# A change to a kernel

A Trainium2 kernel in raw Bass. Each change is traced through the code before it is run; then its result is given, and at the end why.

## The inputs

From the reference program:

~~~python
kernel_name = 'mk_flamingo_gated_d2_seqx_r8_8a2b3d'
~~~

The reference program's inputs, by name, type and shape:

~~~text
x: float32 [16, 64, 256]
ctx_1024: float32 [16, 64, 128]
mask_BxS2_bf1: bool [16, 64]
g_xattn: float32 [2]
g_ffn: float32 [2]
L0_xattn_Wq: float32 [256, 256]
L0_xattn_bq: float32 [256]
L0_xattn_Wk: float32 [128, 256]
L0_xattn_bk: float32 [256]
L0_xattn_Wv: float32 [128, 256]
L0_xattn_bv: float32 [256]
L0_xattn_Wkv_dca: float32 [128, 512]
L0_xattn_bkv_dca: float32 [512]
L0_xattn_qn_w: float32 [16]
L0_xattn_qn_b: float32 [16]
L0_xattn_kn_w: float32 [16]
L0_xattn_kn_b: float32 [16]
L0_xattn_kn_dca_w: float32 [16]
L0_xattn_kn_dca_b: float32 [16]
L0_xattn_Wo: float32 [256, 256]
L0_xattn_bo: float32 [256]
L0_ffn_gate_w: float32 [16, 256]
L0_ffn_Wg: float32 [16, 256, 64]
L0_ffn_Wu: float32 [16, 256, 64]
L0_ffn_Wd: float32 [16, 64, 256]
L0_ffn_sWg: float32 [256, 64]
L0_ffn_sWu: float32 [256, 64]
L0_ffn_sWd: float32 [64, 256]
L0_ffn_shared_gate_w: float32 [256, 1]
L1_xattn_Wq: float32 [256, 2048]
L1_xattn_Wk: float32 [128, 1024]
L1_xattn_Wv: float32 [128, 1024]
L1_xattn_Wo: float32 [2048, 256]
L1_ffn_lut: float32 [16]
L1_ffn_gate_idx: int32 [688, 256]
L1_ffn_up_idx: int32 [688, 256]
L1_ffn_down_idx: int32 [256, 688]
~~~

## The kernel

This version passes the check below. Parts that the changes do not touch are left out, as marked.

~~~python
from contextlib import ExitStack
import numpy as np
import concourse.bass as bass
from concourse import mybir
ALU = mybir.AluOpType
ACT = mybir.ActivationFunctionType
F32 = mybir.dt.float32
F32R = mybir.dt.float32r
BF16 = mybir.dt.bfloat16
I32 = mybir.dt.int32
U32 = mybir.dt.uint32
U8 = mybir.dt.uint8
AX = mybir.AxisListType.X
P = 128
B, S, D = 16, 64, 256
DV = 128
GROUPS = 4
TG = B * S // GROUPS
BG = TG // S
TILES = TG // P
DC = D // P
H0, HD0 = 16, 16
DCA = 16
MAIN = S - DCA
PARTS = ((0, MAIN), (MAIN, S))
PAIRS0 = 4
E, F, TOPK = 16, 64, 4
EC = E * F // P
NL = E + 2
H1, HD1, KV1 = 16, 128, 8
HALF = H1 // 2
PAIRS1 = HALF // 2
HG = H1 // GROUPS
INTER, LUT = 688, 16
FC = -(-INTER // P)
FLAST = INTER - (FC - 1) * P
IG = INTER // GROUPS
DG = D // GROUPS
ROUNDS = (DC * IG, DC * IG, FC * DG)
RMAX = max(ROUNDS)
MASKED = 1e30
NVEC = D + D
NVK = 2 * D
NCOL = 6
NWA = 2 * DC * D + 4 * D
NWC = DC * D + 2 * D
GB = 2 * DC * 4 * F + 2 * D
NWS = DC * 2 * F + D + DC * NL
GCW = HG * D + HG // 2 * 2 * DV + HG * D
NCONST = P + 2 + E
NSEL = (EC + 1) * P
class Signal:
    def __init__(self, sem, per_group):
        self.sem, self.per_group, self.n, self.base = sem, per_group, 0, 0
    def start_at(self, base):
        self.base = base
        return self.sem, base
    def up(self):
        self.n += 1
        return self.sem, 1
    def at(self, g, n):
        return self.sem, g * self.per_group + (n + self.base)
    def last(self, g):
        return self.at(g, self.n)
def build(nc, a):
    ctx = ExitStack()
    with ctx:
        def sb(name, shape, dt=F32):
            return ctx.enter_context(nc.sbuf_tensor(name, shape, dt))[:]
        def sem(name):
            return ctx.enter_context(nc.semaphore(name))
        def signals(phase, **per_group):
            return {k: Signal(sem(f"{phase}_{k}"), n) for k, n in per_group.items()}
        ps = ctx.enter_context(nc.psum_tensor("ps", [P, 8, 512], F32))[:]
# ... lines 75 to 103 left out
        with nc.sbuf_tensor("workA", [P, 13248], F32) as early, \
                nc.sbuf_tensor("workAr", [P, 4 * TG + 2 * DC * TG], F32R) as early_r:
            workA, workAr = early[:], early_r[:]
        wM_hi = sb("wM_hi", [P, H1, D], F32R)
        wM_lo = sb("wM_lo", [P, H1, D], F32R)
        wN_hi = sb("wN_hi", [P, H1, D], F32R)
        wN_lo = sb("wN_lo", [P, H1, D], F32R)
        work = sb("work", [P, 7800])
        workr = sb("workr", [P, 8 * TG + NSEL], F32R)
        def carver(pool):
            at = [0]
            def carve(n):
                at[0] += n
                assert at[0] <= pool.shape[1], at
                return pool[:, at[0] - n:at[0]]
            return carve
        def split_tokens(v):
            return v.rearrange("p c n -> p (c n)")
        def bc_last(v, n):
            return v.unsqueeze(2).broadcast_to([v.shape[0], v.shape[1], n])
        def bc_mid(v, n):
            return v.unsqueeze(1).broadcast_to([v.shape[0], n, v.shape[1]])
        def wA(w):
            kv = w[:, DC * D:DC * D + 4 * D].rearrange("p (j i n) -> p i j n", i=2, j=2)
            return (w[:, 0:DC * D].rearrange("p (c n) -> p c n", c=DC), kv[:, 0], kv[:, 1],
                    w[:, DC * D + 4 * D:NWA].rearrange("p (c n) -> p c n", c=DC))
        wA_hi, wA_lo = shared_r[:, 0:NWA], shared_r[:, NWA:2 * NWA]
        wq_hi, wkv_hi, wkvd_hi, wo_hi = wA(wA_hi)
        wq_lo, wkv_lo, wkvd_lo, wo_lo = wA(wA_lo)
        def wB(w):
            v, n = w.rearrange("p (g n) -> p g n", g=GROUPS), DC * 4 * F
            return (v[:, :, 0:n].rearrange("p g (c n) -> p g c n", c=DC),
                    v[:, :, n:2 * n].rearrange("p g (c n) -> p g c n", c=DC),
                    v[:, :, 2 * n:].rearrange("p g (k n) -> p g k n", k=2))
        eg_hi, eu_hi, ed_hi = wB(wB_hi)
        eg_lo, eu_lo, ed_lo = wB(wB_lo)
        def wS(w):
            n = DC * 2 * F
            return (w[:, 0:n].rearrange("p (c n) -> p c n", c=DC), w[0:F, n:n + D],
                    w[:, n + D:].rearrange("p (c n) -> p c n", c=DC))
        sgu_hi, sd_hi, wr_hi = wS(wS_hi)
        sgu_lo, sd_lo, wr_lo = wS(wS_lo)
        def wF(w):
            n = DC * FC * P
            return (w[:, 0:n].rearrange("p (c n) -> p c n", c=DC), w[:, n:2 * n].rearrange("p (c n) -> p c n", c=DC),
                    w[:, 2 * n:2 * n + FC * D].rearrange("p (c n) -> p c n", c=FC))
        fg_hi, fu_hi, fd_hi = wF(wB_hi)
        fg_lo, fu_lo, fd_lo = wF(wB_lo)
        waited = sem("waited")
        const_in, gates_in, x0_in, x_in, ctxT_in, vec_in, lut_in, mask_in = (
            sem(n) for n in ("const_in", "gates_in", "x0_in", "x_in", "ctxT_in", "vec_in", "lut_in", "mask_in"))
        wA1_in, wA2_in, wS_in, sel_in, setup_pool, setup_act, setup_dve, out_done = (
            sem(n) for n in ("wA1_in", "wA2_in", "wS_in", "sel_in", "setup_pool", "setup_act", "setup_dve", "out_done"))
        front = signals("front", stat=4, var_ready=1, rstd_ready=1, xn_ready=2, xT_done=1, hi_ready=1, lo_ready=1)
        A = signals("A", dve=4, act=1, ctx_hi=2, ctx_lo=2, kv_done=2, q_done=1, kv_ready=6, q_ready=1,
                    squared=1, grp_var=1, grp_guess=1, scaled=1, qT_done=2, kT_ready=2 * PAIRS0,
                    qx_ready=2, scores_done=2, maxed=4, shifted=4, exp_ready=2, summed=4, recip_ready=2,
                    probs_ready=4, pT_done=2, pT_ready=2, pv_done=1, an_ready=4, anT_done=1, an_hi=1, an_lo=1,
                    o_done=1, o_biased=1, x_done=1, prep_hi=1, prep_lo=1)
        centred, wA_hi_ready, wA_lo_ready = sem("centred"), sem("wA_hi_ready"), sem("wA_lo_ready")
        A_prep_in = sem("A_prep_in")
        CH = EC + 1
        Bp = signals("B", dve=12, logits_done=1, shifted=1, exp_ready=1, gate_ready=1, comb_ready=2,
                     combT_done=1, combT_hi=1, combT_lo=1, gu_done=CH, tanh_ready=CH, h1=CH, h2=CH, bc_done=CH,
                     h3=CH, h_hi=CH, h_lo=CH, out_done=1, x_done=TILES, join_done=4, join_hi=4, join_lo=4)
        B_prep_in = sem("B_prep_in")
        C = signals("C", mask_ready=2, ctx_masked=TILES, cx_hi=1, cx_lo=1, q_done=2 * PAIRS1, q_ready=2 * PAIRS1,
                    scores_done=4, maxed=4, shifted=4, exp_ready=4, summed=4, recip_ready=4, probs_ready=4,
                    pT_done=4, pT_hi=4, pT_lo=4, z_done=2 * BG, z_hi=2 * BG, z_lo=2 * BG, out_done=2, x_done=2,
                    bits=4 * 3, level1=8 * 3, chosen=3 * 3, dec_hi=3, dec_lo=3)
        C_nat_in, C_idx_in = sem("C_nat_in"), sem("C_idx_in")
        Dp = signals("D", gu_done=FC, tanh_ready=FC, h1=FC, h3=FC, h_hi=FC, h_lo=FC, out_done=1,
                     x_done=TILES)
        free_at_start = [s.start_at(n) for s, n in ((A["x_done"], 1), (Bp["x_done"], 1), (C["x_done"], 1),
                                                    (Dp["x_done"], 1), (Bp["h2"], 3), (Dp["h3"], 3))]
        def front_stats(dve, f, g):
            for t in range(TILES):
                nc.vector.bn_stats(stats[:, t, :], x[:, g * TILES + t, :]).then_inc(*front["stat"].up())
            for t in range(TILES):
                dve.wait_ge(*front["stat"].at(f, t + 1))
                dve.sem_inc(waited, 1)
                nc.vector.bn_aggr(mv[:, t, :], stats[:, t, :]).then_inc(*front["stat"].up())
            dve.wait_ge(*front["stat"].at(f, 4))
            nc.vector.tensor_scalar(ve, mv[:, :, 1], 1e-5, None, ALU.add).then_inc(*front["var_ready"].up())
        def front_norm(dve, f, g):
            dve.wait_ge(*front["rstd_ready"].at(f, 1))
            for t in range(TILES):
                nc.vector.tensor_scalar(xn[:, t, :], x[:, g * TILES + t, :], mv[:, t, 0:1], rstd[:, t:t + 1],
                                        ALU.subtract, ALU.mult).then_inc(*front["xn_ready"].up())
        def front_dve(dve, f, g):
            front_stats(dve, f, g)
            front_norm(dve, f, g)
        def front_pool(pool, f):
            pool.wait_ge(*front["var_ready"].at(f, 1))
            nc.gpsimd.tensor_tensor(rstd, ve, expo, ALU.pow).then_inc(*front["rstd_ready"].up())
        def turn(src, to):
            for c in range(DC):
                for t in range(TILES):
                    last = nc.tensor.transpose(ps[:, to, c * TG + t * P:c * TG + (t + 1) * P],
                                               src[:, t, c * P:(c + 1) * P], ident)
            return last
        def front_pe(pe, f, to):
            pe.wait_ge(*front["xn_ready"].at(f, TILES))
            turn(xn, to).then_inc(*front["xT_done"].up())
        def front_upper(act, f, to):
            act.wait_ge(*front["xT_done"].at(f, 1))
            nc.scalar.copy(split_tokens(xT_hi), ps[:, to, :]).then_inc(*front["hi_ready"].up())
        def front_lower(dve, f, to):
            dve.wait_ge(*front["hi_ready"].at(f, 1))
            nc.vector.tensor_tensor(split_tokens(xT_lo), ps[:, to, :], split_tokens(xT_hi).bitcast(F32),
                                    ALU.subtract).then_inc(*front["lo_ready"].up())
        def x_split(pe, f):
            pe.wait_ge(*front["hi_ready"].at(f, 1))
            pe.wait_ge(*front["lo_ready"].at(f, 1))
        def after(g):
            return (g + 1) % GROUPS
        def mm3(out, l_hi, l_lo, r_hi, r_lo, start, stop, loose=False):
            for i, (l, r) in enumerate(((l_hi, r_hi), (l_hi, r_lo), (l_lo, r_hi))):
                last = nc.tensor.matmul(out, l, r, start=start and i == 0, stop=stop and i == 2)
            return last
        take = carver(workA)
        qk = take(TILES * 2 * D)
        qk4 = qk.rearrange("p (t k n) -> p t k n", t=TILES, k=2)
        heads = qk.rearrange("p (h n) -> p h n", n=HD0)
        sq = take(TILES * 2 * D)
        probs = take(TILES * 1024).rearrange("p (t k n) -> p t k n", t=TILES, n=S)
        pT = take(TILES * 1024).rearrange("p (t k n) -> p t k n", t=TILES, n=P)
        vz = take(TILES * 8 * 2 * 32).rearrange("p (t k b n) -> p t k b n", t=TILES, k=8, b=2)
        vec, veck = take(NVEC), take(NVK)
        bq, bo, bkv = vec[:, 0:D], vec[:, D:2 * D], veck
        cols = take(NCOL)
        q_scale, q_shift = take(2), take(2)
        vnext = take(TILES * D).rearrange("p (t n) -> p t n", t=TILES)
        kx = take(DC * BG * PAIRS0 * S).rearrange("p (k a n) -> p k a n", a=PAIRS0, n=S)
        qx = take(2 * DC * TG).rearrange("p (k h n) -> p k h n", h=2, n=S)
        an = take(TILES * D).rearrange("p (t n) -> p t n", t=TILES)
        gsum, gssq, gvar, gln, guess, gsq, gfix, grs = (take(64) for _ in range(8))
        mxA, smA, rcA = (take(64).rearrange("p (t n) -> p t n", t=TILES) for _ in range(3))
        take_r = carver(workAr)
        ctxm = [take_r(TG).rearrange("p (b n) -> p b n", b=BG) for _ in range(4)]
        aT_hi, aT_lo = (take_r(DC * TG).rearrange("p (c n) -> p c n", c=DC) for _ in range(2))
        def ctx_rows(g, lo, hi):
            return ctx_T[:, bass.ds(g * TG, TG)].rearrange("p (b n) -> p b n", b=BG)[:, :, lo:hi]
        def pe_A_kv(pe, n):
            pe.wait_ge(*A["ctx_hi"].at(n, 2))
            pe.wait_ge(*A["ctx_lo"].at(n, 2))
            for t in range(TILES):
                m = [c.rearrange("p b n -> p (b n)")[:, t * P:(t + 1) * P] for c in ctxm]
                mm3(ps[:, 4 + t, :], m[0], m[1], wkv_hi, wkv_lo, True, False)
                mm3(ps[:, 4 + t, :], m[2], m[3], wkvd_hi, wkvd_lo, False, True).then_inc(*A["kv_done"].up())
        def pe_A_q(pe, n):
            x_split(pe, n)
            for t in range(TILES):
                for c in range(DC):
                    last = mm3(ps[:, 6, t * D:(t + 1) * D], xT_hi[:, c, t * P:(t + 1) * P],
                               xT_lo[:, c, t * P:(t + 1) * P], wq_hi[:, c, :], wq_lo[:, c, :], c == 0, c == DC - 1)
            last.then_inc(*A["q_done"].up())
# ... lines 261 to 278 left out
        def act_A_ctx(act, n):
            for i, (lo, hi) in enumerate(PARTS):
                nc.scalar.copy(ctxm[2 * i][:, :, lo:hi], ctx_rows(n, lo, hi)).then_inc(*A["ctx_hi"].up())
        def act_A_square(act, n):
            act.wait_ge(*A["kv_ready"].at(n, 4))
            act.wait_ge(*A["q_ready"].at(n, 1))
            nc.scalar.activation(sq, qk, ACT.Square).then_inc(*A["squared"].up())
        def act_A_guess(act, n):
            act.wait_ge(*A["grp_var"].at(n, 1))
            nc.scalar.activation(gln, gvar, ACT.Ln).then_inc(*A["act"].up())
            act.wait_ge(*A["act"].at(n, 1))
            nc.scalar.activation(guess, gln, ACT.Exp, scale=-0.5).then_inc(*A["grp_guess"].up())
        def act_A_qk(act, n):
            act.wait_ge(*A["qT_done"].at(n, 1))
            for h in range(2):
                nc.scalar.activation(qx[:, :, h, :], ps[:, 4, :].rearrange("p (k n) -> p k n", n=S), ACT.Identity,
                                     scale=q_scale[:, h:h + 1], bias=q_shift[:, h:h + 1]
                                     ).then_inc(*A["qx_ready"].up())
        def dve_A_ctx(dve, n):
            for i, (lo, hi) in enumerate(PARTS):
                dve.wait_ge(*A["ctx_hi"].at(n, i + 1))
                nc.vector.tensor_tensor(ctxm[2 * i + 1][:, :, lo:hi], ctx_rows(n, lo, hi),
                                        ctxm[2 * i][:, :, lo:hi].bitcast(F32), ALU.subtract
                                        ).then_inc(*A["ctx_lo"].up())
        def dve_A_kv(dve, n):
            for t in range(TILES):
                dve.wait_ge(*A["kv_done"].at(n, t + 1))
                nc.vector.tensor_tensor(qk4[:, t, 1, :], ps[:, 4 + t, 0:D], bkv[:, 0:D],
                                        ALU.add).then_inc(*A["kv_ready"].up())
                nc.vector.tensor_tensor(vnext[:, t, :], ps[:, 4 + t, D:2 * D], bkv[:, D:2 * D],
                                        ALU.add).then_inc(*A["kv_ready"].up())
        def dve_A_q(dve, n):
            dve.wait_ge(*A["q_done"].at(n, 1))
            nc.vector.tensor_tensor(qk4[:, :, 0, :], ps[:, 6, :].rearrange("p (t n) -> p t n", t=TILES),
                                    bc_mid(bq, TILES), ALU.add).then_inc(*A["q_ready"].up())
        def dve_A_var(dve, n):
            dve.wait_ge(*A["squared"].at(n, 1))
            nc.vector.tensor_reduce(gssq, sq.rearrange("p (h n) -> p h n", n=HD0), AX, ALU.add
                                    ).then_inc(*A["dve"].up())
            dve.wait_ge(*A["dve"].at(n, 1))
            nc.vector.tensor_scalar(gvar, gssq, 1.0 / HD0, 1e-6, ALU.mult, ALU.add).then_inc(*A["grp_var"].up())
# ... lines 320 to 330 left out
        def dve_A_values(dve, n):
            dve.wait_ge(*A["kv_ready"].at(n, 4))
            for b in range(2):
                r = slice(S * b, S * b + S)
                nc.vector.tensor_copy(vz[r, :, :, b, :], vnext[r].rearrange("p t (k n) -> p t k n", n=32)
                                      ).then_inc(*A["kv_ready"].up())
# ... lines 337 to 345 left out
        def pe_A_probs(pe, g, t):
            pe.wait_ge(*A["probs_ready"].at(g, 2 * t + 2))
            for k in range(8):
                last = nc.tensor.transpose(ps[:, 2 * t + k // 4, k % 4 * P:(k % 4 + 1) * P],
                                           probs[:, t, 2 * k:2 * k + 2, :].rearrange("p a b -> p (a b)"), ident)
            last.then_inc(*A["pT_done"].up())
# ... lines 352 to 360 left out
        def pe_A_turn_out(pe, g):
            pe.wait_ge(*A["an_ready"].at(g, 4))
            turn(an, 6).then_inc(*A["anT_done"].up())
# ... lines 364 to 371 left out
        def act_A_exp(act, g, t):
            act.wait_ge(*A["shifted"].at(g, 2 * t + 2))
            v = split_tokens(probs[:, t])
            nc.scalar.activation(v, v, ACT.Exp, scale=HD0 ** -0.5).then_inc(*A["exp_ready"].up())
        def act_A_probs(act, g, t):
            act.wait_ge(*A["pT_done"].at(g, t + 1))
            nc.scalar.copy(split_tokens(pT[:, t]), split_tokens(ps[:, 2 * t:2 * t + 2, :])
                           ).then_inc(*A["pT_ready"].up())
        def act_A_an(act, g):
            act.wait_ge(*A["pv_done"].at(g, 1))
            for b in range(2):
                for h in range(2):
                    src = ps[S * h:S * h + S, 6:8, :].rearrange("p t (k b h n) -> p (t k) b h n", b=2, h=2, n=HD0)
                    dst = an[S * b:S * b + S].rearrange("p t (k h n) -> p (t k) h n", k=8, h=2)
                    nc.scalar.copy(dst[:, :, h, :], src[:, :, b, h, :]).then_inc(*A["an_ready"].up())
        def act_A_upper(act, g):
            act.wait_ge(*A["anT_done"].at(g, 1))
            nc.scalar.copy(split_tokens(aT_hi), ps[:, 6, :]).then_inc(*A["an_hi"].up())
        def act_A_prep(act, g):
            act.wait_ge(A_prep_in, g * 16 + 16)
            nc.scalar.copy(wB_hi[:, bass.ds(g * GB, GB)], stage[:, 0:GB]).then_inc(*A["prep_hi"].up())
# ... lines 393 to 403 left out
        def dve_A_sum(dve, g, t):
            dve.wait_ge(*A["exp_ready"].at(g, t + 1))
            for i, (lo, hi) in enumerate(PARTS):
                nc.vector.tensor_reduce(smA[:, t, 16 * i:16 * i + 16], probs[:, t, :, lo:hi], AX,
                                        ALU.add).then_inc(*A["summed"].up())
            dve.wait_ge(*A["summed"].at(g, 2 * t + 2))
            nc.vector.reciprocal(rcA[:, t, :], smA[:, t, :]).then_inc(*A["recip_ready"].up())
        def dve_A_lower(dve, g):
            dve.wait_ge(*A["an_hi"].at(g, 1))
            nc.vector.tensor_tensor(split_tokens(aT_lo), ps[:, 6, :], split_tokens(aT_hi).bitcast(F32),
                                    ALU.subtract).then_inc(*A["an_lo"].up())
        def dve_A_add(dve, g):
# ... lines 416 to 420 left out
            nc.vector.scalar_tensor_tensor(out=xg, in0=an, scalar=tg[:, 0:1], in1=xg, op0=ALU.mult,
                                           op1=ALU.add).then_inc(*A["x_done"].up())
        def pool_A_scale(pool, g, t):
            pool.wait_ge(*A["recip_ready"].at(g, t + 1))
            for i, (lo, hi) in enumerate(PARTS):
                v = probs[:, t, :, lo:hi]
                nc.gpsimd.tensor_tensor(v, v, bc_last(rcA[:, t, 16 * i:16 * i + 16], hi - lo),
                                        ALU.mult).then_inc(*A["probs_ready"].up())
        def pool_A_prep(pool, g):
            pool.wait_ge(*A["prep_hi"].at(g, 1))
            nc.gpsimd.tensor_tensor(wB_lo[:, bass.ds(g * GB, GB)], stage[:, 0:GB],
                                    wB_hi[:, bass.ds(g * GB, GB)].bitcast(F32), ALU.subtract
                                    ).then_inc(*A["prep_lo"].up())
        def pe_A_start(pe):
            front_pe(pe, 0, 7)
            pe_A_kv(pe, 0)
            pe_A_q(pe, 0)
            front_pe(pe, 1, 7)
            pe_A_turn(pe, 0)
            for t in range(TILES):
                pe_A_scores(pe, 0, t)
        def pe_A(pe, g, more):
# ... lines 443 to 453 left out
            pe_A_probs(pe, g, 1)
            pe.wait_ge(*A["x_done"].at(g, 0))
            pe_A_values(pe, g, 1)
            if more:
                pe.wait_ge(*front["lo_ready"].at(g + 2, 1))
                pe_A_scores(pe, n, 0)
            pe_A_turn_out(pe, g)
# ... lines 461 to 519 left out
            dve_A_q(dve, 0)
            dve_A_values(dve, 0)
            dve.wait_ge(x_in, 16)
            front_dve(dve, 1, 1)
            dve_A_var(dve, 0)
            front_lower(dve, 1, 7)
            dve_A_scale(dve, 0)
            dve.wait_ge(lut_in, 16)
            lp = lut.rearrange("p (j b) -> p j b", b=2)
            nc.vector.tensor_tensor(lut_step, lp[:, :, 1], lp[:, :, 0], ALU.subtract).then_inc(setup_dve, 1)
            dve.wait_ge(mask_in, 32)
            nc.vector.tensor_copy(mask_n, mask_n8).then_inc(setup_dve, 1)
            nc.vector.memset(ones_row, 1.0).then_inc(setup_dve, 1)
            dve_A_k(dve, 0)
            dve.wait_ge(setup_act, 1)
            nc.vector.tensor_tensor(wS_lo, stage[:, GB:GB + NWS], wS_hi.bitcast(F32),
                                    ALU.subtract).then_inc(setup_dve, 1)
        def dve_A(dve, g, more):
            n = g + 1
            if more:
                dve_A_ctx(dve, n)
            dve_A_shift(dve, g, 0)
            if more:
                dve_A_kv(dve, n)
                dve_A_q(dve, n)
            dve_A_sum(dve, g, 0)
            if more:
                dve_A_var(dve, n)
            dve_A_shift(dve, g, 1)
            if more:
                front_stats(dve, g + 2, (g + 2) % GROUPS)
                dve_A_scale(dve, n)
            dve_A_sum(dve, g, 1)
            if more:
                front_norm(dve, g + 2, (g + 2) % GROUPS)
                dve_A_k(dve, n)
                front_lower(dve, g + 2, 1)
            dve_A_lower(dve, g)
            if more:
                dve_A_values(dve, n)
            dve_A_add(dve, g)
            dve.wait_ge(*A["x_done"].at(g, 1))
        def pool_A_start(pool):
            front_pool(pool, 0)
            front_pool(pool, 1)
        def pool_A(pool, g, more):
            pool_A_prep(pool, g)
            pool_A_scale(pool, g, 0)
            if more:
                front_pool(pool, g + 2)
            pool_A_scale(pool, g, 1)
        def sp_A(sp, g):
            sp.dma_start(stage[:, 0:GB], a["wB"][bass.ds(g, 1)].rearrange("o p n -> p (o n)")).then_inc(A_prep_in, 16)
            sp.wait_ge(A_prep_in, g * 16 + 16)
            sp.sem_inc(waited, 1)
            sp.wait_ge(*A["prep_lo"].at(g, 1))
            sp.sem_inc(waited, 1)
        take = carver(work)
        lgs = take(TILES * NL).rearrange("p (t n) -> p t n", t=TILES)
        m8, ixf = (take(TILES * 8).rearrange("p (t n) -> p t n", t=TILES) for _ in range(2))
        ix = take(TILES * 8).bitcast(U32).rearrange("p (t n) -> p t n", t=TILES)
        ex, chosen, wsel = (take(TILES * E).rearrange("p (t n) -> p t n", t=TILES) for _ in range(3))
        comb = take(TILES * (E + 1)).rearrange("p (t n) -> p t n", t=TILES)
        eq = take(TILES * E * TOPK).rearrange("p (t n k) -> p t n k", t=TILES, k=TOPK)
        wsum, wrec, whalf, sgate = (take(TILES) for _ in range(4))
        th, h1, h2, h3 = ([take(TG) for _ in range(3)] for _ in range(4))
        take_r = carver(workr)
        h_hi, h_lo = ([take_r(TG) for _ in range(3)] for _ in range(2))
        combT_hi, combT_lo = (take_r(TG)[0:E + 1] for _ in range(2))
        sel = take_r((EC + 1) * P)[0:E + 1].rearrange("p (k n) -> p k n", k=EC + 1)
        logits = ps[:, 0, 0:TILES * NL]
        combT = ps[0:E + 1, 6, TG:2 * TG]
        wqT, wkT = stage[:, 0:HG * D].rearrange("p (h n) -> p h n", h=HG), \
            stage[:, HG * D:HG * D + HG // 2 * DV].rearrange("p (h n) -> p h n", h=HG // 2)
        wvT = stage[:, HG * D + HG // 2 * DV:HG * D + HG * DV].rearrange("p (h n) -> p h n", h=HG // 2)
        wo1 = stage[:, HG * D + HG * DV:GCW].rearrange("p (h n) -> p h n", h=HG)
        JOIN = ((wM_hi, wM_lo), (wM_hi, wM_lo), (wN_hi, wN_lo), (wN_hi, wN_lo))
        def rows_B(k):
            return P if k < EC else F
        def gate_of(k):
            return ps[:, (3, 4, 1)[k % 3], 0:TG]
        def up_of(k):
            return ps[:, (3, 4, 1)[k % 3], TG:2 * TG]
        def up_B(k):
            return up_of(k) if k < EC else gate_of(k)[F:2 * F]
        def spread_of(k):
            return ps[:, (5, 2)[k % 2], 0:TG]
        def pe_B(pe, g):
            x_split(pe, 4 + g)
            for t in range(TILES):
                for c in range(DC):
                    last = mm3(logits[:, t * NL:(t + 1) * NL], xT_hi[:, c, t * P:(t + 1) * P],
                               xT_lo[:, c, t * P:(t + 1) * P], wr_hi[:, c, :], wr_lo[:, c, :], c == 0, c == DC - 1)
            last.then_inc(*Bp["logits_done"].up())
            def gate_up(k):
                pe.wait_ge(*Bp["h2"].at(g, k - 2))
                if k < EC:
                    col = slice(k % 2 * P, k % 2 * P + P)
                    for o, w_hi, w_lo in ((gate_of(k), eg_hi, eg_lo), (up_of(k), eu_hi, eu_lo)):
                        for c in range(DC):
                            last = mm3(o, w_hi[:, k // 2, c, col],
                                       w_lo[:, k // 2, c, col], xT_hi[:, c, :], xT_lo[:, c, :], c == 0, c == DC - 1)
                else:
                    for c in range(DC):
                        last = mm3(gate_of(k), sgu_hi[:, c, :], sgu_lo[:, c, :], xT_hi[:, c, :],
                                   xT_lo[:, c, :], c == 0, c == DC - 1)
                last.then_inc(*Bp["gu_done"].up())
            def spread(k):
                if k >= 2:
                    pe.wait_ge(*Bp["h3"].at(g, k - 1))
                o = spread_of(k)
                nc.tensor.matmul(o, sel[:, k, :], combT_hi, start=True, stop=False)
                nc.tensor.matmul(o, sel[:, k, :], combT_lo, start=False, stop=True).then_inc(*Bp["bc_done"].up())
            def down(k):
                pe.wait_ge(*Bp["h_hi"].at(g, k + 1))
                pe.wait_ge(*Bp["h_lo"].at(g, k + 1))
                n = rows_B(k)
                d_hi, d_lo = (ed_hi[:, k // 2, k % 2, :], ed_lo[:, k // 2, k % 2, :]) if k < EC else (sd_hi, sd_lo)
                for t in range(TILES):
                    last = mm3(ps[:, 6 + t, 0:D], h_hi[k % 3][0:n, t * P:(t + 1) * P],
                               h_lo[k % 3][0:n, t * P:(t + 1) * P], d_hi, d_lo, k == 0, k == EC)
                return last
            def join(r):
                if r == 0:
                    pe.wait_ge(B_prep_in, g * 16 + 16)
                    pe.wait_ge(*Bp["dve"].at(g, 1))
                if r:
                    pe.wait_ge(*Bp["join_lo"].at(g, r))
                for i in range(2):
                    h = 2 * (r % 2) + i
                    for c in range(DC) if r < 2 else ():
                        last = nc.tensor.matmul(ps[:, 0, i * D + c * DV:i * D + (c + 1) * DV],
                                                wqT[:, h, c * P:(c + 1) * P], wkT[:, h // 2, :], start=True, stop=True)
                    if r >= 2:
                        last = nc.tensor.matmul(ps[:, 0, i * D:(i + 1) * D], wvT[:, h // 2, :],
                                                wo1[:, h, :], start=True, stop=True)
                last.then_inc(*Bp["join_done"].up())
            gate_up(0)
            gate_up(1)
            join(0)
            gate_up(2)
            pe.wait_ge(*Bp["x_done"].at(g, 0))
            pe.wait_ge(*Bp["comb_ready"].at(g, 2))
            for t in range(TILES):
                last = nc.tensor.transpose(combT[:, t * P:(t + 1) * P], comb[:, t, :], ident)
            last.then_inc(*Bp["combT_done"].up())
            pe.wait_ge(*Bp["combT_hi"].at(g, 1))
            pe.wait_ge(*Bp["combT_lo"].at(g, 1))
            spread(0)
            spread(1)
            for k in range(3, EC + 1):
                gate_up(k)
                if k == EC:
                    pe.wait_ge(*Bp["join_lo"].at(g, 4))
                    front_pe(pe, 5 + g, 0)
                down(k - 3)
                spread(k - 1)
                if k in (3, 5, 7):
                    join(k // 2)
            down(EC - 2)
            spread(EC)
            down(EC - 1)
            down(EC).then_inc(*Bp["out_done"].up())
        def act_B(act, g):
            def tanh(k):
                act.wait_ge(*Bp["gu_done"].at(g, k + 1))
                n = rows_B(k)
                nc.scalar.activation(th[k % 3][0:n], gate_of(k)[0:n], ACT.Tanh,
                                     scale=0.5).then_inc(*Bp["tanh_ready"].up())
            def upper(k):
                act.wait_ge(*Bp["h3"].at(g, k + 1))
                n = rows_B(k)
                nc.scalar.copy(h_hi[k % 3][0:n], h3[k % 3][0:n]).then_inc(*Bp["h_hi"].up())
            def join(r):
                act.wait_ge(*Bp["join_done"].at(g, r + 1))
                w = JOIN[r][0][:, bass.ds(g * HG + 2 * (r % 2), 2), :]
                nc.scalar.copy(w, ps[:, 0, :].rearrange("p (h n) -> p h n", h=2)).then_inc(*Bp["join_hi"].up())
            tanh(0)
            act.wait_ge(*Bp["shifted"].at(g, 1))
            nc.scalar.activation(ex, ex, ACT.Exp).then_inc(*Bp["exp_ready"].up())
            nc.scalar.activation(sgate, lgs[:, :, E], ACT.Tanh, scale=0.5).then_inc(*Bp["gate_ready"].up())
            tanh(1)
            join(0)
            tanh(2)
            act.wait_ge(*Bp["combT_done"].at(g, 1))
            nc.scalar.copy(combT_hi, combT).then_inc(*Bp["combT_hi"].up())
            upper(0)
            for k in range(3, EC + 1):
                tanh(k)
                upper(k - 2)
                if k in (3, 5, 7):
                    join(k // 2)
            front_upper(act, 5 + g, 0)
            upper(EC - 1)
            upper(EC)
        def dve_B(dve, g):
            front_stats(dve, 5 + g, after(g))
            def gated(k):
                n = rows_B(k)
                dve.wait_ge(*Bp["tanh_ready"].at(g, k + 1))
                nc.vector.scalar_tensor_tensor(out=h1[k % 3][0:n], in0=th[k % 3][0:n], scalar=1.0,
                                               in1=gate_of(k)[0:n], op0=ALU.add,
                                               op1=ALU.mult).then_inc(*Bp["h1"].up())
                dve.wait_ge(*Bp["h1"].at(g, k + 1))
                nc.vector.tensor_tensor(h2[k % 3][0:n], h1[k % 3][0:n], up_B(k), ALU.mult).then_inc(*Bp["h2"].up())
            def weighted(k):
                n = rows_B(k)
                dve.wait_ge(*Bp["h2"].at(g, k + 1))
                dve.wait_ge(*Bp["bc_done"].at(g, k + 1))
                nc.vector.tensor_tensor(h3[k % 3][0:n], h2[k % 3][0:n], spread_of(k)[0:n],
                                        ALU.mult).then_inc(*Bp["h3"].up())
            def join(r):
                dve.wait_ge(*Bp["join_hi"].at(g, r + 1))
                hi, lo = (w[:, bass.ds(g * HG + 2 * (r % 2), 2), :] for w in JOIN[r])
                nc.vector.tensor_tensor(lo, ps[:, 0, :].rearrange("p (h n) -> p h n", h=2),
                                        hi.bitcast(F32), ALU.subtract).then_inc(*Bp["join_lo"].up())
            dve.wait_ge(*Bp["logits_done"].at(g, 1))
            nc.vector.tensor_copy(lgs, logits.rearrange("p (t n) -> p t n", t=TILES)
                                  ).then_inc(*Bp["dve"].up())
            dve.wait_ge(*Bp["dve"].last(g))
            dve.sem_inc(waited, 1)
            for t in range(TILES):
                nc.vector.max(m8[:, t, :], lgs[:, t, 0:E]).then_inc(*Bp["dve"].up())
            dve.wait_ge(*Bp["dve"].last(g))
            nc.vector.tensor_tensor(ex, lgs[:, :, 0:E], m8[:, :, 0:1].broadcast_to([P, TILES, E]),
                                    ALU.subtract).then_inc(*Bp["shifted"].up())
            for t in range(TILES):
                nc.vector.max_index(ix[:, t, :], m8[:, t, :], lgs[:, t, 0:E]).then_inc(*Bp["dve"].up())
            dve.wait_ge(*Bp["dve"].last(g))
            nc.vector.tensor_copy(ixf, ix).then_inc(*Bp["dve"].up())
            dve.wait_ge(*Bp["dve"].last(g))
            nc.vector.tensor_tensor(eq, iota.unsqueeze(1).unsqueeze(3).broadcast_to([P, TILES, E, TOPK]),
                                    ixf[:, :, 0:TOPK].unsqueeze(2).broadcast_to([P, TILES, E, TOPK]),
                                    ALU.is_equal).then_inc(*Bp["dve"].up())
            dve.wait_ge(*Bp["dve"].last(g))
            nc.vector.tensor_reduce(chosen, eq, AX, ALU.add).then_inc(*Bp["dve"].up())
            dve.wait_ge(*Bp["dve"].last(g))
            dve.wait_ge(*Bp["exp_ready"].at(g, 1))
            nc.vector.tensor_tensor(wsel, ex, chosen, ALU.mult).then_inc(*Bp["dve"].up())
            dve.wait_ge(*Bp["dve"].last(g))
            nc.vector.tensor_reduce(wsum, wsel, AX, ALU.add).then_inc(*Bp["dve"].up())
            dve.wait_ge(*Bp["dve"].last(g))
            nc.vector.reciprocal(wrec, wsum).then_inc(*Bp["dve"].up())
            dve.wait_ge(*Bp["dve"].last(g))
            nc.vector.tensor_scalar(whalf, wrec, 0.5, None, ALU.mult).then_inc(*Bp["dve"].up())
            dve.wait_ge(*Bp["dve"].last(g))
            nc.vector.tensor_tensor(comb[:, :, 0:E], wsel, bc_last(whalf, E), ALU.mult).then_inc(*Bp["comb_ready"].up())
            dve.wait_ge(*Bp["gate_ready"].at(g, 1))
            nc.vector.tensor_scalar(comb[:, :, E], sgate, 0.25, 0.25, ALU.mult, ALU.add).then_inc(*Bp["comb_ready"].up())
            gated(0)
            gated(1)
            join(0)
            dve.wait_ge(*Bp["combT_hi"].at(g, 1))
            nc.vector.tensor_tensor(combT_lo, combT, combT_hi.bitcast(F32),
                                    ALU.subtract).then_inc(*Bp["combT_lo"].up())
            gated(2)
            weighted(0)
            front_norm(dve, 5 + g, after(g))
            for k in range(3, EC + 1):
                weighted(k - 2)
                gated(k)
                if k in (3, 5, 7):
                    join(k // 2)
            weighted(EC - 1)
            front_lower(dve, 5 + g, 0)
            weighted(EC)
            dve.wait_ge(*Bp["out_done"].at(g, 1))
            for t in range(TILES):
                xt = x[:, g * TILES + t, :]
                nc.vector.scalar_tensor_tensor(out=xt, in0=ps[:, 6 + t, 0:D], scalar=tg[:, 1:2], in1=xt,
                                               op0=ALU.mult, op1=ALU.add).then_inc(*Bp["x_done"].up())
            dve.wait_ge(*Bp["x_done"].at(g, TILES))
        def pool_B(pool, g):
            front_pool(pool, 5 + g)
            for k in range(EC + 1):
                n = rows_B(k)
                pool.wait_ge(*Bp["h_hi"].at(g, k + 1))
                nc.gpsimd.tensor_tensor(h_lo[k % 3][0:n], h3[k % 3][0:n], h_hi[k % 3][0:n].bitcast(F32),
                                        ALU.subtract).then_inc(*Bp["h_lo"].up())
        def sp_B(sp, g):
            sp.dma_start(stage, a["wC"][bass.ds(g, 1)].rearrange("o p n -> p (o n)")).then_inc(B_prep_in, 16)
            sp.wait_ge(B_prep_in, g * 16 + 16)
            sp.sem_inc(waited, 1)
            sp.wait_ge(*Bp["join_done"].at(g, 4))
            sp.sem_inc(waited, 1)
        take = carver(work)
        qt = take(PAIRS1 * 2 * TG).rearrange("p (j b h n) -> p j b h n", j=PAIRS1, b=BG, h=2)
        pC = take(2 * 512).rearrange("p (s k n) -> p s k n", s=2, k=8)
        mxC, smC, rcC = (take(4 * 8).rearrange("p (s n) -> p s n", s=4) for _ in range(3))
        bits = take(4 * RMAX).bitcast(I32).rearrange("p (b n) -> p b n", b=4)
        lev = take(8 * RMAX).rearrange("p (j n) -> p j n", j=8)
        take_r = carver(workr)
        pT_hi, pT_lo = (take_r(TILES * 512).rearrange("p (t n) -> p t n", t=TILES) for _ in range(2))
        cx_hi, cx_lo = (take_r(TILES * DV).rearrange("p (t n) -> p t n", t=TILES) for _ in range(2))
        z_hi, z_lo = (shared_r[:, i * HALF * TG:(i + 1) * HALF * TG].rearrange("p (h n) -> p h n", h=HALF)
                      for i in range(2))
        idx = stage[:, 0:sum(ROUNDS)].bitcast(I32)
        TURNED = (5, 0)
        def q_of(n):
            return ps[:, (1, 7)[n % 2], :]
        POOL_LEVEL1 = 5
        def z_of(n):
            return ps[:, (6, 7, 1)[n % 3], :]
        ctx_g = stage[:, sum(ROUNDS):sum(ROUNDS) + TG]
        def decoded(w, g, r):
            if r < 2:
                return w[r][:, :, bass.ds(g * IG, IG)]
            return w[2][:, :, bass.ds(g * DG, DG)]
        def shape_r(v, r):
            return v.rearrange("p (c n) -> p c n", c=DC if r < 2 else FC)
        def pe_C(pe, g):
            x_split(pe, 8 + g)
            def queries(u):
                for j in range(PAIRS1):
                    n = u * PAIRS1 + j
                    if n >= 2:
                        pe.wait_ge(*C["q_ready"].at(g, n - 1))
                    for h in range(2):
                        hh = 2 * n + h
                        for c in range(DC):
                            last = mm3(q_of(n)[:, h * TG:(h + 1) * TG], wM_hi[:, hh, c * DV:(c + 1) * DV],
                                       wM_lo[:, hh, c * DV:(c + 1) * DV], xT_hi[:, c, :], xT_lo[:, c, :],
                                       c == 0, c == DC - 1)
                    last.then_inc(*C["q_done"].up())
            def scores(u):
                if u == 0:
                    pe.wait_ge(*C["mask_ready"].at(g, 2))
                for s in range(2):
                    if u:
                        pe.wait_ge(*C["shifted"].at(g, s + 1))
                    nc.tensor.matmul(ps[:, 3 + s, :], ones_row, mask_rows.rearrange("p a n -> p (a n)"),
                                     start=True, stop=False)
                    pe.wait_ge(*C["q_ready"].at(g, u * PAIRS1 + 2 * s + 2))
                    for jj in range(2):
                        for b in range(BG):
                            k = jj * BG + b
                            last = nc.tensor.matmul(ps[:, 3 + s, k * S:(k + 1) * S],
# ... lines 857 to 881 left out
            def output(u, t):
                pe.wait_ge(*C["z_lo"].at(g, u * BG + 2 * t + 2))
                if t == 0:
                    pe.wait_ge(*C["x_done"].at(g, u))
                for h in range(HALF):
                    hh = u * HALF + h
# ... lines 888 to 917 left out
            def exps(u, s):
                act.wait_ge(*C["shifted"].at(g, 2 * u + s + 1))
                v = split_tokens(pC[:, s])
                nc.scalar.activation(v, v, ACT.Exp, scale=HD1 ** -0.5).then_inc(*C["exp_ready"].up())
            def upper_probs(u):
                for s in range(2):
                    act.wait_ge(*C["pT_done"].at(g, 2 * u + s + 1))
                    dst = pT_hi.rearrange("p t (j n) -> p t j n", j=PAIRS1)[:, :, 2 * s:2 * s + 2, :]
                    nc.scalar.copy(dst.rearrange("p t j n -> p j t n"),
                                   ps[:, TURNED[s], :].rearrange("p (j t n) -> p j t n", j=2, t=2)
                                   ).then_inc(*C["pT_hi"].up())
            def upper_z(u, k):
                act.wait_ge(*C["z_done"].at(g, u * BG + k + 1))
                if u and k == 0:
                    act.wait_ge(*C["out_done"].at(g, 1))
                nc.scalar.copy(z_hi[:, :, k * S:(k + 1) * S],
                               z_of(u * BG + k).rearrange("p (h n) -> p h n", h=HALF)).then_inc(*C["z_hi"].up())
            def level1(r):
                n = ROUNDS[r]
                act.wait_ge(*C["bits"].at(g, 4 * r + 1))
                for j in range(POOL_LEVEL1, 8):
                    nc.scalar.activation(lev[:, j, 0:n], bits[:, 0, 0:n], ACT.Identity, scale=lut_step[:, j:j + 1],
                                         bias=lut[:, 2 * j:2 * j + 1]).then_inc(*C["level1"].up())
            def upper_decoded(r):
                act.wait_ge(*C["chosen"].at(g, 3 * r + 3))
                nc.scalar.copy(decoded((fg_hi, fu_hi, fd_hi), g, r), shape_r(lev[:, 0, 0:ROUNDS[r]], r)
                               ).then_inc(*C["dec_hi"].up())
# ... lines 945 to 967 left out
        def dve_C(dve, g):
# ... lines 969 to 987 left out
            def sums(u, s):
                n = 2 * u + s
                dve.wait_ge(*C["exp_ready"].at(g, n + 1))
                nc.vector.tensor_reduce(smC[:, n, :], pC[:, s], AX, ALU.add).then_inc(*C["summed"].up())
                dve.wait_ge(*C["summed"].at(g, n + 1))
                nc.vector.reciprocal(rcC[:, n, :], smC[:, n, :]).then_inc(*C["recip_ready"].up())
# ... lines 994 to 1000 left out
            def lower_z(u, k):
                dve.wait_ge(*C["z_hi"].at(g, u * BG + k + 1))
                nc.vector.tensor_tensor(z_lo[:, :, k * S:(k + 1) * S],
                                        z_of(u * BG + k).rearrange("p (h n) -> p h n", h=HALF),
                                        z_hi[:, :, k * S:(k + 1) * S].bitcast(F32),
                                        ALU.subtract).then_inc(*C["z_lo"].up())
            def add(u):
                dve.wait_ge(*C["out_done"].at(g, u + 1))
                if u:
                    dve.wait_ge(*C["x_done"].at(g, 1))
                xg = x[:, bass.ds(g * TILES, TILES), :]
                nc.vector.scalar_tensor_tensor(out=xg, in0=ps[:, 2, :].rearrange("p (t n) -> p t n", t=TILES),
                                               scalar=tg[:, 2:3], in1=xg, op0=ALU.mult,
                                               op1=ALU.add).then_inc(*C["x_done"].up())
            def take_bits(r):
                n, o = ROUNDS[r], sum(ROUNDS[:r])
# ... lines 1017 to 1062 left out
            add(1)
            dve.wait_ge(*C["x_done"].at(g, 2))
        def pool_C(pool, g):
            front_pool(pool, 9 + g)
            def scale(u):
                for s in range(2):
                    n = 2 * u + s
                    pool.wait_ge(*C["recip_ready"].at(g, n + 1))
                    nc.gpsimd.tensor_tensor(pC[:, s], pC[:, s], bc_last(rcC[:, n, :], S),
                                            ALU.mult).then_inc(*C["probs_ready"].up())
# ... lines 1073 to 1081 left out
            def lower(r):
                pool.wait_ge(*C["dec_hi"].at(g, r + 1))
                nc.gpsimd.tensor_tensor(decoded((fg_lo, fu_lo, fd_lo), g, r), shape_r(lev[:, 0, 0:ROUNDS[r]], r),
                                        decoded((fg_hi, fu_hi, fd_hi), g, r).bitcast(F32),
                                        ALU.subtract).then_inc(*C["dec_lo"].up())
# ... lines 1087 to 1110 left out
        def rows_D(k):
            return P if k < FC - 1 else FLAST
        def pe_D(pe, g, more):
            x_split(pe, 12 + g)
            def gate_up(k):
                pe.wait_ge(*Dp["h3"].at(g, k - 2))
                for o, w_hi, w_lo in ((gate_of(k), fg_hi, fg_lo), (up_of(k), fu_hi, fu_lo)):
                    for c in range(DC):
                        last = mm3(o, w_hi[:, c, k * P:(k + 1) * P],
                                   w_lo[:, c, k * P:(k + 1) * P], xT_hi[:, c, :], xT_lo[:, c, :], c == 0, c == DC - 1)
                last.then_inc(*Dp["gu_done"].up())
            def down(k):
                n = rows_D(k)
                if k == 0:
                    pe.wait_ge(*Dp["x_done"].at(g, 0))
                pe.wait_ge(*Dp["h_hi"].at(g, k + 1))
                pe.wait_ge(*Dp["h_lo"].at(g, k + 1))
                for t in range(TILES):
                    last = mm3(ps[:, 6 + t, 0:D], fh_hi[k % 3][0:n, t * P:(t + 1) * P],
                               fh_lo[k % 3][0:n, t * P:(t + 1) * P], fd_hi[0:n, k, :], fd_lo[0:n, k, :],
                               k == 0, k == FC - 1)
                return last
            gate_up(0)
            gate_up(1)
            for k in range(2, FC):
                gate_up(k)
                if more and k == FC - 1:
                    front_pe(pe, 13 + g, 0)
                down(k - 2)
            down(FC - 2)
            down(FC - 1).then_inc(*Dp["out_done"].up())
        def act_D(act, g, more):
            def tanh(k):
                n = rows_D(k)
                act.wait_ge(*Dp["gu_done"].at(g, k + 1))
                nc.scalar.activation(fth[k % 3][0:n], gate_of(k)[0:n], ACT.Tanh,
                                     scale=0.5).then_inc(*Dp["tanh_ready"].up())
            def upper(k):
                n = rows_D(k)
                act.wait_ge(*Dp["h3"].at(g, k + 1))
                nc.scalar.copy(fh_hi[k % 3][0:n], fh3[k % 3][0:n]).then_inc(*Dp["h_hi"].up())
            tanh(0)
            for k in range(1, FC):
# ... lines 1154 to 1158 left out
        def dve_D(dve, g, more):
            for k in range(FC):
# ... lines 1161 to 1164 left out
                n = rows_D(k)
                dve.wait_ge(*Dp["tanh_ready"].at(g, k + 1))
                nc.vector.scalar_tensor_tensor(out=fh1[k % 3][0:n], in0=fth[k % 3][0:n], scalar=1.0,
                                               in1=gate_of(k)[0:n], op0=ALU.add,
                                               op1=ALU.mult).then_inc(*Dp["h1"].up())
                dve.wait_ge(*Dp["h1"].at(g, k + 1))
                nc.vector.scalar_tensor_tensor(out=fh3[k % 3][0:n], in0=fh1[k % 3][0:n], scalar=0.5,
                                               in1=up_of(k)[0:n], op0=ALU.mult,
                                               op1=ALU.mult).then_inc(*Dp["h3"].up())
            if more:
                front_lower(dve, 13 + g, 0)
            dve.wait_ge(*Dp["out_done"].at(g, 1))
            for t in range(TILES):
                xt = x[:, g * TILES + t, :]
                nc.vector.scalar_tensor_tensor(out=xt, in0=ps[:, 6 + t, 0:D], scalar=tg[:, 3:4], in1=xt,
                                               op0=ALU.mult, op1=ALU.add).then_inc(*Dp["x_done"].up())
            dve.wait_ge(*Dp["x_done"].at(g, TILES))
        def pool_D(pool, g, more):
            for k in range(FC):
                if more and k == 2:
                    front_pool(pool, 13 + g)
                n = rows_D(k)
                pool.wait_ge(*Dp["h_hi"].at(g, k + 1))
                nc.gpsimd.tensor_tensor(fh_lo[k % 3][0:n], fh3[k % 3][0:n], fh_hi[k % 3][0:n].bitcast(F32),
                                        ALU.subtract).then_inc(*Dp["h_lo"].up())
        def sp_D(sp, g):
            sp.wait_ge(*Dp["x_done"].at(g, TILES))
            sp.dma_start(a["out"][bass.ds(g * TILES, TILES)].rearrange("t p n -> p t n"),
                         x[:, bass.ds(g * TILES, TILES), :]).then_inc(out_done, 16)
# ... lines 1194 to 1227 left out
        def _(pe):
# ... lines 1229 to 1235 left out
            pe.wait_ge(setup_act, 2)
            pe.wait_ge(*A["x_done"].at(GROUPS, 0))
            with pe.Fori(0, GROUPS) as g:
                pe_B(pe, g)
            pe.wait_ge(*Bp["x_done"].at(GROUPS, 0))
            with pe.Fori(0, GROUPS) as g:
                pe_C(pe, g)
            pe.wait_ge(*C["dec_lo"].at(GROUPS, 0))
            pe.wait_ge(*C["x_done"].at(GROUPS, 0))
            with pe.Fori(0, GROUPS - 1) as g:
                pe_D(pe, g, True)
            pe_D(pe, GROUPS - 1, False)
        @block.scalar
        def _(act):
# ... lines 1250 to 1261 left out
            act_A(act, GROUPS - 1, False)
            act.wait_ge(*A["x_done"].at(GROUPS, 0))
            with act.Fori(0, GROUPS) as g:
                act_B(act, g)
            act.wait_ge(setup_dve, 6)
            act.wait_ge(*Bp["x_done"].at(GROUPS, 0))
            with act.Fori(0, GROUPS) as g:
                act_C(act, g)
            act.wait_ge(*C["x_done"].at(GROUPS, 0))
            with act.Fori(0, GROUPS - 1) as g:
                act_D(act, g, True)
# ... lines 1273 to 1293 left out
        def _(pool):
# ... lines 1295 to 1302 left out
            pool_A(pool, GROUPS - 1, False)
            pool.wait_ge(*A["x_done"].at(GROUPS, 0))
            with pool.Fori(0, GROUPS) as g:
                pool_B(pool, g)
            pool.wait_ge(setup_dve, 6)
            pool.wait_ge(*Bp["x_done"].at(GROUPS, 0))
            with pool.Fori(0, GROUPS) as g:
                pool_C(pool, g)
            pool.wait_ge(*C["x_done"].at(GROUPS, 0))
            with pool.Fori(0, GROUPS - 1) as g:
                pool_D(pool, g, True)
            pool_D(pool, GROUPS - 1, False)
        for name, phase, times in (("A", A, 2), ("B", Bp, 1), ("C", C, 1), ("D", Dp, 2)):
            for key, s in phase.items():
                assert s.n == times * s.per_group, (name, key, s.n, s.per_group)
def laid_out(i):
# ... lines 1319 to 1323 left out
    def chunks(w):
        return w.reshape(-1, P, w.shape[1]).transpose(1, 0, 2).reshape(P, -1)
    def by_head(w):
        return w.reshape(w.shape[:-1] + (H0, 2, HD0)).swapaxes(-3, -2).reshape(w.shape)
# ... lines 1328 to 1333 left out
    f["cols"] = np.stack([np.tile(i[f"L0_xattn_{n}"], P // HD0)
# ... lines 1335 to 1365 left out
    f["const"] = const
    sel = np.zeros((E + 1, EC + 1, P), np.float32)
    for k_ in range(EC):
        for e in range(2):
            sel[2 * k_ + e, k_, e * F:(e + 1) * F] = 1
    sel[E, EC, :] = 1
    f["sel"] = sel.reshape(E + 1, NSEL)
    return {k_: np.ascontiguousarray(v_) for k_, v_ in f.items()}
def kernel(**inputs):
# ... lines 1375 to 1378 left out
    a = {k: nc.dram_tensor(f"in_{k}", v.shape, mybir.dt.from_np(v.dtype), kind="ExternalInput").ap()
         for k, v in arrays.items()}
    a["out"] = nc.dram_tensor("out", (GROUPS * TILES, P, D), F32, kind="ExternalOutput").ap()
# ... lines 1382 to 1385 left out
~~~

## The check

Each version is built for the chip and then run in the instruction-level simulator with its race detector on. The run must end, and the outputs must be finite and agree with the reference within bounds. A version can fail by a data race, a semaphore race, a deadlock, NaN or inf, wrong values, a read of memory that it has not written, or a refusal by the build. The simulator fills memory that was never written with NaN and refuses most reads of bytes that still belong to an earlier tile.

## Change 1, to the kernel above

~~~diff
--- before.py
+++ after.py
@@ -587,7 +587,7 @@
         h_hi, h_lo = ([take_r(TG) for _ in range(3)] for _ in range(2))
         combT_hi, combT_lo = (take_r(TG)[0:E + 1] for _ in range(2))
         sel = take_r((EC + 1) * P)[0:E + 1].rearrange("p (k n) -> p k n", k=EC + 1)
-        logits = ps[:, 0, 0:TILES * NL]
+        logits = ps[:, 2, 0:TILES * NL]
         combT = ps[0:E + 1, 6, TG:2 * TG]
         wqT, wkT = stage[:, 0:HG * D].rearrange("p (h n) -> p h n", h=HG), \
             stage[:, HG * D:HG * D + HG // 2 * DV].rearrange("p (h n) -> p h n", h=HG // 2)
@@ -642,7 +642,6 @@
             def join(r):
                 if r == 0:
                     pe.wait_ge(B_prep_in, g * 16 + 16)
-                    pe.wait_ge(*Bp["dve"].at(g, 1))
                 if r:
                     pe.wait_ge(*Bp["join_lo"].at(g, r))
                 for i in range(2):
@@ -663,21 +662,30 @@
             for t in range(TILES):
                 last = nc.tensor.transpose(combT[:, t * P:(t + 1) * P], comb[:, t, :], ident)
             last.then_inc(*Bp["combT_done"].up())
+            gate_up(3)
             pe.wait_ge(*Bp["combT_hi"].at(g, 1))
             pe.wait_ge(*Bp["combT_lo"].at(g, 1))
             spread(0)
             spread(1)
-            for k in range(3, EC + 1):
+            join(1)
+            gate_up(4)
+            down(0)
+            spread(2)
+            down(1)
+            spread(3)
+            for k in range(5, EC + 1):
                 gate_up(k)
+                if k == 5:
+                    join(2)
                 if k == EC:
-                    pe.wait_ge(*Bp["join_lo"].at(g, 4))
+                    pe.wait_ge(*Bp["join_lo"].at(g, 3))
                     front_pe(pe, 5 + g, 0)
                 down(k - 3)
                 spread(k - 1)
-                if k in (3, 5, 7):
-                    join(k // 2)
             down(EC - 2)
             spread(EC)
+            pe.wait_ge(*front["lo_ready"].at(5 + g, 1))
+            join(3)
             down(EC - 1)
             down(EC).then_inc(*Bp["out_done"].up())
         def act_B(act, g):
@@ -707,11 +715,12 @@
             for k in range(3, EC + 1):
                 tanh(k)
                 upper(k - 2)
-                if k in (3, 5, 7):
+                if k in (3, 5):
                     join(k // 2)
             front_upper(act, 5 + g, 0)
             upper(EC - 1)
             upper(EC)
+            join(3)
         def dve_B(dve, g):
             front_stats(dve, 5 + g, after(g))
             def gated(k):
@@ -778,11 +787,12 @@
             for k in range(3, EC + 1):
                 weighted(k - 2)
                 gated(k)
-                if k in (3, 5, 7):
+                if k in (3, 5):
                     join(k // 2)
             weighted(EC - 1)
             front_lower(dve, 5 + g, 0)
             weighted(EC)
+            join(3)
             dve.wait_ge(*Bp["out_done"].at(g, 1))
             for t in range(TILES):
                 xt = x[:, g * TILES + t, :]
~~~

### Trace

1. The diff in order.
 - `logits` moves from PSUM bank 0 to bank 2, 36 columns.
 - `join(0)` on PE loses `pe.wait_ge(*Bp["dve"].at(g, 1))`.
 - PE: `gate_up(3)` goes ahead of the `combT` waits. `join(1)`, `gate_up(4)`, `down(0)`, `spread(2)`, `down(1)` and `spread(3)` are unrolled. `join(2)` sits at k=5. The wait before `front_pe` drops from join_lo 4 to 3. `join(3)` goes after `spread(EC)`, behind a wait on front `lo_ready`.
 - ACT and DVE: `join(3)` leaves the loop for the end of the phase, after `upper(EC)` and `weighted(EC)`.

2. Constants: EC = 16·64/128 = 8, so chunks run 0..8, and TG = 256. `gate_of` uses banks 3, 4, 1. `spread_of` uses bank 5 for even k and bank 2 for odd k. Down projections and `combT` use banks 6 and 7. Bank 0 now holds the joins and the front transpose.

3. Does `logits` in bank 2 meet `spread(1)`? DVE reads logits once, `nc.vector.tensor_copy(lgs, logits...)`. `spread(1)` issues after PE waits `combT_lo`, which DVE produces after `comb`, itself computed from `lgs`; the intermediate `Bp["dve"].last(g)` waits put that copy first. From the other side, the previous group's last bank 2 user is `spread(7)`, read by `weighted(7)`. PE's `down(7)` waits `h_hi` at 8, which ACT raises after `h3` 8, so the read is over before the next group's logits. For g=0, `A["x_done"].at(GROUPS, 0)` = 4+1 covers phase A. Bank 2 is safe.

4. `gate_up(3)` early: bank 3 last held chunk 0. `Bp["h2"].at(g, 1)` with base 3 needs 9g+1 real increments, which is `gated(0)`'s final read. DVE reaches `gated(0)` without `combT`, so the wait is met and no overwrite occurs.

5. Is there a circular wait?
 - `join(1)` needs join_lo 1: ACT `join(0)` follows `tanh(1)`, DVE's follows `gated(1)`. Both need the logits matmuls, `gate_up(0)`, `gate_up(1)` and `join(0)`.
 - `gate_up(4)` needs `gated(1)`. `down(0)` needs `upper(0)`, hence `weighted(0)` and `spread(0)`, already issued. `down(1)` needs `upper(1)`, in ACT's k=3 trip after `tanh(3)`; `gate_up(3)` is issued.
 - `join(2)` at k=5 needs join_lo 2: ACT `join(1)` after `upper(1)`, DVE `join(1)` after `gated(3)`. Both are reachable.
 - ACT's `join(2)` at its k=5 trip needs join_done 3, and PE issues that before `down(2)`. `upper(3)` needs bc_done 4, which `spread(3)` gives.
 - At k=8, join_lo 3 comes from DVE's k=5 trip. `front_lower` needs `weighted(7)` and `spread(7)`, both before the new `lo_ready` wait. ACT's `front_upper` precedes `upper(7)`.
 - ACT's final `join(3)` follows `upper(8)`, which needs `spread(8)`, already issued; `down(8)` needs only `h_hi` 9 and `h_lo` 9.
 The orders agree on every engine, so a deadlock is not visible.

6. Bank 0 within one group: `join(r)` for r≥1 waits join_lo r, so each join's ACT and DVE reads finish first. `front_pe` waits join_lo 3. `join(3)` waits front `lo_ready` at (5+g, 1), which follows `hi_ready`, so the transposed x has been read by both engines. All in order.

7. Bank 0 across groups: what stops `join(0)` of g+1 from overwriting `join(3)` of g? The readers are ACT `nc.scalar.copy(w, ps[:, 0, :]...)` and DVE `nc.vector.tensor_tensor(lo, ps[:, 0, :]...)`. The PE waits between `join(3)` of g=0 and `join(0)` of g=1 are, one by one:
 - `down(7)`, `down(8)`: `h_hi` and `h_lo` up to 9. ACT raises h_hi 9 in `upper(EC)`, which stands before its `join(3)`. No cover.
 - `x_split(pe, 5)`: front hi_ready and lo_ready, both raised before PE even issued `join(3)`. No cover.
 - `gate_up(0)` of g=1: h2 real count ≥ 7. `gate_up(1)`: ≥ 8, so `gated(7)` of g=0. DVE's `join(3)` comes after `weighted(8)`. No cover.
 - `B_prep_in` ≥ 32: SP issues that DMA after `Bp["join_done"].at(0, 4)`, a PE increment. It shows that the matmuls ended, not that ACT or DVE read the result.

8. Does some later wait come in time? `pe.wait_ge(*Bp["x_done"].at(g, 0))` needs DVE's residual add of the previous group, which follows DVE `join(3)`, but PE reaches it after `gate_up(2)`, thus after `join(0)`. `Bp["join_lo"].at(g, 4)` no longer appears anywhere. The deleted `Bp["dve"].at(g, 1)` would have needed DVE's logits copy of g=1, issued after DVE's `join(3)` and its wait on `x_done`; it is gone. No semaphore path remains from join_hi 4 or join_lo 4 of g to `join(0)` of g+1.

9. Can program order stand in? The readers are ACT and DVE, the writer TensorE; the Trainium skill's architecture overview says engines run in parallel and synchronise only through semaphores. Its PSUM page says a TensorE write and an ACT or DVE access to one bank and quadrant at once raise a collision. The DMA's latency plus the logits and gate matmuls probably let the readers finish first in time, but that is no ordering. The accesses overlap in all 512 columns of bank 0.

10. At the phase end, PE waits `Bp["x_done"].at(GROUPS, 0)` before phase C uses bank 0 as `TURNED[1]`; DVE raises that after the last `join(3)`. `stage` is reloaded only after join_done 4. Apart from `logits` in bank 2, operands and shapes are unchanged, so build legality is unaffected. Left-out lines in `pe_C` do not touch the boundary between groups of B.

11. Weighing: the unordered pair is PE `join(0)` of groups 1..3 against the ACT copy and DVE subtract of the prior group's `join(3)`, all in bank 0. If timing alone separates them the values would be right, but a race detector working from semaphore order should report it. Deadlock and wrong values rank well below. A data race is forecast.

Verdict before the run: it fails with a data race (chance of passing: 13 in 100).

### Result

The version failed with a data race.

~~~text
PsumBankConflict: PSUM bank conflict (core 0): PE WRITE(ps) and the earlier DVE READ(ps) both use PSUM bank 0, partitions 0-31, and nothing orders them: the earlier instruction is DVE instruction #272 and engine PE is only synchronized with DVE instructions through #271.
Prior Instruction I-2445 : DVE TensorTensor out=[dt.float32r@wN_lo_set:R[DVE_tmp_2448][[4096, 128], [1, 512]]] in=[dt.float32@ps_set:[[4096, 128], [1, 512]], dt.float32@wN_hi_set:R[DVE_tmp_2446][[4096, 128], [1, 512]]] op=AluOpType.subtract  update:S[B_join_lo]++1
Current Instruction I-515 :  PE Matmult wait:S[B_prep_in]>=R[PE_tmp_512] out=[dt.float32@ps_set:[[4096, 128], [1, 128]]] in=[dt.float32@stage_set+1024:[[2560, 128], [1, 128]], dt.float32@stage_set:[[2560, 128], [1, 128]]] start_tensor_calc=True stop_tensor_calc=True tile_size=(128, 128) tile_position=(0, 0) 
~~~

## Trying a fix

Trace step 7 found this fault. The message's earlier read, I-2445, is DVE's `join(3)` raising `B_join_lo`; the current write, I-515, is PE's `join(0)` in bank 0 behind `B_prep_in`. PE is synchronized with DVE only through #271, one short of #272. `Bp["x_done"]` is waited on too late.

~~~diff
--- before.py
+++ after.py
@@ -656,7 +656,7 @@
             gate_up(0)
             gate_up(1)
+            pe.wait_ge(*Bp["x_done"].at(g, 0))
             join(0)
             gate_up(2)
-            pe.wait_ge(*Bp["x_done"].at(g, 0))
             pe.wait_ge(*Bp["comb_ready"].at(g, 2))
             for t in range(TILES):
~~~

`Bp["x_done"].at(g, 0)` asks for 2g+1: the starting 1 plus both adds of every earlier group. Those adds follow DVE's `join(3)`, which waited for ACT's `join_hi`, so both bank 0 readers are covered. PE has already issued `down(EC)` for that group, so no circular wait arises. `combT` still stands behind the wait, and no count changes. The remaining risk is a second conflict hidden by the first, perhaps around bank 2. Chance of passing: 90 in 100.

The patched version passed the check.

The passing run confirms that the moved wait supplies the missing order and exposes no second fault; the patched version was not run on a chip. It is a cure, slightly wider than needed: `join(0)` and `gate_up(2)` now also wait for the previous group's two residual adds. The change's order of joins stays. The forecast's "starting 1" is set in `free_at_start`; the line that raises it is not printed.

## Why change 1 failed

The rule comes from the message: two engines that use one PSUM bank on the same 32 partitions need a semaphore path between them. Before the change there were such paths, among them the `join_lo` 4 wait ahead of `front_pe`, and the `Bp["dve"].at(g, 1)` wait ahead of the next `join(0)`.

On a chip the PSUM page makes an overlap a collision, but the reload of `stage` (1,310,720 bytes, about 5 µs by the DMA page's fit) likely outlasts the readers. Not run.

The trace in hindsight. The forecast of the trace was right. Step 7 decided it, by listing PE's waits after `join(3)` and finding that each stops short of the readers; step 8 closed the late `x_done` wait, the one that the patch then moved ahead of `join(0)`. Recounted, h2 needs 7 and 8 real increments at `gate_up(0)` and `gate_up(1)` of group 1, and `B_prep_in` needs 32. Step 9's "probably let the readers finish first" is a guess about timing, not run on a chip. The failing run names only the DVE read, so that the ACT copy was unordered too rests on the code. The patched version passing agrees with steps 3 to 6.

To carry over. When a PSUM bank's last use in a loop trip moves to the trip's end, or a wait is deleted from its first use, check that some wait before the next trip's first write reaches the last reader, not merely the last matmul or an earlier read on that engine.
